# A change to a kernel

A Trainium2 kernel in raw Bass. Each change is traced through the code before it is run; then its result is given, and at the end why.

## The inputs

From the reference program:

~~~python
kernel_name = 'mk_adaln_ffn_d2_seqx_r4_2459a0'
~~~

The reference program's inputs, by name, type and shape:

~~~text
x: float32 [2, 1024, 256]
itok_Sx32_0_1023: int32 [1024, 32]
condB_uprev: float32 [2]
itok_B_0_15: int32 [2]
mask_SxS_bk0: bool [1024, 1024]
mask_Sx32_bk1: bool [1024, 32]
L0_cond_Wq: float32 [256, 256]
L0_cond_bq: float32 [256]
L0_cond_Wk: float32 [256, 256]
L0_cond_bk: float32 [256]
L0_cond_Wv: float32 [256, 256]
L0_cond_bv: float32 [256]
L0_cond_Wo: float32 [256, 256]
L0_cond_bo: float32 [256]
L0_ffn_w1: float32 [256, 1024]
L0_ffn_b1: float32 [1024]
L0_ffn_w2: float32 [1024, 256]
L0_ffn_b2: float32 [256]
L1_cond_fc1_w: float32 [1024, 256]
L1_cond_fc1_b: float32 [1024]
L1_cond_fc2_w: float32 [192, 1024]
L1_cond_fc2_b: float32 [192]
L1_cond_experts_w: float32 [16, 64, 1024]
L1_cond_experts_b: float32 [16, 64]
L1_ffn_router_w: float32 [8, 256]
L1_ffn_expert_weights: float32 [8, 256, 256]
~~~

## The kernel

This version passes the check below. Parts that the changes do not touch are left out, as marked.

~~~python
import concourse.bass as bass
from concourse import mybir
from contextlib import ExitStack
import numpy as np
F32 = mybir.dt.float32
F32R = mybir.dt.float32r
F16 = mybir.dt.float16
BF16 = mybir.dt.bfloat16
I32 = mybir.dt.int32
U8 = mybir.dt.uint8
U32 = mybir.dt.uint32
ALU = mybir.AluOpType
ACT = mybir.ActivationFunctionType
AX = mybir.AxisListType
P = 128
B, S, D, H = 2, 1024, 256, 16
DH = D // H
K_SPARSE = 32
N = B * S
KD = D // P
WIDTH = 1024
KW = WIDTH // P
# ... lines 23 to 26 left out
GROUPS = H // HG
# ... lines 28 to 36 left out
QC = 512
CHUNKS = N // QC
TT_ = QC // P
UNITS = B * GROUPS
# ... lines 41 to 47 left out
EXPERTS_AT = (9, 13, 17, 21, 25)
# ... lines 49 to 56 stand in the diff
STEPS = 8
# ... lines 58 to 60 left out
FILLS = 2 * UNITS
# ... lines 62 to 72 left out
        self.T = keys
# ... lines 74 to 84 left out
def bass_adaln_ffn(nc, io, out, spread, room, made):
    ctx = ExitStack()
    with ctx:
        def sb(name, shape, dt, at=ctx):
            return at.enter_context(nc.sbuf_tensor(name, shape, dt))
        def sem(name):
            return ctx.enter_context(nc.semaphore(name))
# ... lines 92 to 94 left out
        attT = sb("attT", [P, KD, N], F32)
        cols = sb("cols", [P, 20], F32)
# ... lines 97 to 100 left out
        psG = ctx.enter_context(nc.psum_tensor("psG", [P, 2, 512], F32))
        psS = ctx.enter_context(nc.psum_tensor("psS", [P, 2, 512], F32))
        psO = ctx.enter_context(nc.psum_tensor("psO", [P, 2, 512], F32))
        psM = ctx.enter_context(nc.psum_tensor("psM", [P, 2, 512], F32))
# ... lines 105 to 118 left out
        L = {k: sem("ld_" + k) for k in ("cst", "ramp", "x0", "x1", "wqkv", "bqkv", "idx", "entries", "u", "small", "cols", "mask", "far", "far0", "far1")}
        s = {k: sem(k) for k in ("consts_ready", "idx_ready", "lam_exp", "self_setup", "greatest", "greatest_full",
                                 "flag_ready", "attention_done")}
        ATTENTION_SEMS = (
# ... lines 123 to 131 left out
        FEW_SEMS = (
            "cleared", "consts", "ones", "bc_full", "bc_out", "eq_ready", "eq_used", "proj_full", "proj_out", "kv_out",
            "w_out", "turned_full", "neg_out",
# ... lines 135 to 145 stand in the diff
                                           ALU.add, ALU.mult).then_inc(s["idx_ready"], 1)
# ... lines 147 to 155 left out
            nc.vector.tensor_scalar(lam[:, 5, :], lam[:, 2, :], -1.0, 1.0, ALU.mult, ALU.add).then_inc(s["self_setup"], 1)
# ... lines 157 to 166 left out
        def setup_tensor(pe):
            pe.wait_ge(s["greatest"], 1)
            pe.wait_ge(L["cst"], 16)
            nc.tensor.transpose(psM[0:1, 0, 0:P], flags[:, 0:1], ident).then_inc(s["greatest_full"], 1)
# ... lines 171 to 179 left out
            nc.scalar.activation(lam[:, 1, :], lam[:, 0, :], ACT.Exp, scale=-ALPHA).then_inc(s["lam_exp"], 1)
# ... lines 181 to 187 stand in the diff
                self.VA = sb("few_VA", [P, B, NT, H * VC], F32, at)
# ... lines 189 to 199 left out
                    self.EQ = sb("few_EQ", [P, EQ_RING, S], F16, place)
# ... lines 201 to 226 left out
            def due(self):
                n_jobs = UNITS * JOBS
                for t in range(-LEAD, n_jobs + LAG + 20):
# ... lines 230 to 240 left out
                    if (t + 3) % HALF == 0 and 1 <= (t + 3) // HALF < FILLS:
                        yield "fill", (t + 3) // HALF
                    for tt in range(NT):
# ... lines 244 to 251 stand in the diff
                        yield "query_rows", (t - 4) // 2
                    for half in range(2):
                        after = n - 6 - half
# ... lines 255 to 273 left out
            def query_halves(self, f):
                u, half = divmod(f, 2)
# ... lines 276 to 278 left out
            def misc_order(self):
                order = []
                for what, i in [*self.opening(), *self.due()]:
                    if what == "project" and i >= B * (NT + NQ) - LATE_TILES:
                        order.append(("proj_out", i))
                    if what == "guard_keys" and i % 2 == 0:
                        order += [("qg_out", i), ("qg_out", i + 1), ("kt_out", i // 2)]
                    if what == "score_keys":
# ... lines 287 to 292 stand in the diff
                        order += [("at_out", 2 * i), ("at_out", 2 * i + 1)]
                return order
            def misc_bank(self, name, i):
                return psM[:, self.bank_of[name, i], :]
            def prepare(self):
                order = self.misc_order()
                self.order = order
                self.bank_of = {key: n % 2 for n, key in enumerate(order)}
            def pool(self, pool):
# ... lines 302 to 307 left out
                for what, i in [*self.opening(), *self.due()]:
# ... lines 309 to 315 left out
                    if what == "split_keys":
                        for b in range(B):
                            pool.wait_ge(self.s["k_copied"], b + 1)
                            k, ka = self.key_parts(b)
                            nc.gpsimd.tensor_tensor(ka[:, :, 16:32], k, ka[:, :, 0:16].bitcast(F32),
                                                    ALU.subtract).then_inc(self.s["ka_ready"], 1)
# ... lines 322 to 324 left out
            def tensor(self, pe):
                order = self.order
                at = {key: n for n, key in enumerate(order)}
                tiles = list(self.projected_tiles())
# ... lines 329 to 335 stand in the diff
                pe.wait_ge(s["idx_ready"], 1)
                pe.wait_ge(self.s["consts"], 2)
                for what, i in self.opening():
                    if what == "spread":
                        flat = self.spread_bank(i)[:, :, :].rearrange("p a b -> p (a b)")
# ... lines 341 to 347 left out
                    if what == "project":
# ... lines 349 to 360 left out
                        w0, w1 = (0, D) if is_q else (D, 3 * D)
# ... lines 362 to 365 left out
                    if what == "count":
                        k, tt = divmod(i, NT)
                        pe.wait_ge(self.s["eq_ready"], 4 * (i + 1))
                        bank = psS if tt else psG
# ... lines 370 to 380 left out
                    if what == "turn_counts":
# ... lines 382 to 384 left out
                        flat = psO[:, :, :].rearrange("p a b -> p (a b)")
                        for m in range(HALF):
                            for tt in range(NT):
                                a = m * FEW_KEYS + tt * P
                                q0 = (i * HALF + m) * P
                                mm = nc.tensor.matmul(flat[:, a:a + P], self.W[:, tt, q0:q0 + P], self.identb[:, :],
                                                      start=True, stop=True)
# ... lines 392 to 397 stand in the diff
                            pe.wait_ge(self.s["s_exp"], 2 * JOBS * UNITS)
                        dense_tensor(pe, jobs[i:i + 1])
# ... lines 400 to 499 left out
            def act(self, act):
# ... lines 501 to 503 left out
                for what, i in [*self.opening(), *self.due()]:
# ... lines 505 to 509 left out
                    if what == "counted":
                        for tt in range(NT):
                            act.wait_ge(self.s["eq_used"], STEPS * NT - NT + 1 + tt)
                            bank = psS if tt else psG
                            nc.scalar.copy(self.W[:, tt, :], bank[:, :, :].rearrange("p a b -> p (a b)")).then_inc(self.s["w_out"], 1)
                    if what == "copy_keys":
                        act.wait_ge(self.s["cleared"], 4)
                        act.wait_ge(self.s["kv_out"], B * NT)
                        for b in range(B):
                            k, ka = self.key_parts(b)
                            nc.scalar.copy(ka[:, :, 0:16], k).then_inc(self.s["k_copied"], 1)
                            mm = nc.scalar.copy(ka[:, :, 32:48], k)
                        mm.then_inc(self.s["k_twice"], 1)
                    if what == "fill":
# ... lines 524 to 527 left out
                            act.wait_ge(self.s["qa_full"], (i - SLOTS + 1) * HALF // 2)
# ... lines 529 to 534 stand in the diff
                        act.wait_ge(self.s["at_out"], 2 * 2)
                        act.wait_ge(self.s["q_lo"], FILLS)
                        attention_hi(act, 0)
                    if what == "ahead":
                        if i == 0:
                            act.wait_ge(self.s["g_scores"], 2 * JOBS * UNITS)
                            act.wait_ge(L["cols"], 16)
# ... lines 542 to 588 left out
                    if what in ("take0", "take1"):
                        half = int(what[-1])
# ... lines 591 to 594 left out
                    if what == "turn":
                        b, half = divmod(i, GROUPS // 2)
# ... lines 597 to 603 left out
            def vector(self, dve):
# ... lines 605 to 625 left out
                for what, i in self.opening():
# ... lines 627 to 643 left out
                    if what == "turn_counts":
                        dve.wait_ge(self.s["turned_full"], i + 1)
# ... lines 646 to 655 stand in the diff
                            dve.wait_ge(self.s["qa_full"], (f - SLOTS) * HALF // 2 + st // 2 + 1)
                        if i == 0:
                            dve.wait_ge(self.s["cleared"], 4)
                        for p in range(2):
                            dve.wait_ge(self.s["g_scores"], 2 * i + p + 1)
# ... lines 661 to 667 stand in the diff
                        pr = Pr[:, i % JOBS, :]
# ... lines 669 to 675 stand in the diff
                        dve.wait_ge(self.s["on_full"], 2 * i + 2)
                        ps = psM[:, :, :].rearrange("p k n -> p (k n)").rearrange("p (q h w) -> p q h w", h=HG, w=VW)
# ... lines 678 to 682 left out
                                                ALU.mult).then_inc(self.s["on_out"], 2)
# ... lines 684 to 690 stand in the diff
                self.QG = sb("QG" + tag, [P, 2, sh.SQ], F32R, at)
                self.KT = sb("KT" + tag, [P, sh.T], F32, at)
# ... lines 693 to 839 left out
            def tensor(self, pe):
                sh = self.sh
                log = []
                def misc(kind, n):
                    if len(log) >= 2:
                        pe.wait_ge(self.s[log[-2][0]], log[-2][1] + 1)
                    log.append((kind, n))
                    return psM[:, len(log) % 2, :]
                pe.wait_ge(L["cst"], 16)
                def project(n):
                    if n >= 4:
                        pe.wait_ge(self.s["proj_out"], n - 3)
                    if n < B * sh.NT:
                        b, tt = divmod(n, sh.NT)
                        w0, w1 = D, 3 * D
                    else:
                        b, tt = divmod(n - B * sh.NT, S // P)
                        w0, w1 = 0, D
# ... lines 858 to 864 left out
                for c in range(sh.NC):
# ... lines 866 to 898 left out
                    for what, i in self.due(c):
                        u = i // JOBS
                        if what == "guard_keys":
                            b, g = divmod(i, GROUPS)
                            ug = u0 + i
                            half = ug // 2
# ... lines 905 to 953 left out
                        if what == "score":
# ... lines 955 to 958 left out
                            flat = psS[:, :, :].rearrange("p a b -> p (a b)")
# ... lines 960 to 1003 left out
            def act(self, act):
                sh = self.sh
                mi = 0
                def misc():
                    nonlocal mi
                    mi += 1
                    return psM[:, mi % 2, :]
                for c in range(sh.NC):
# ... lines 1012 to 1024 left out
                    for what, i in self.due(c):
# ... lines 1026 to 1037 left out
                        if what == "guard_keys" and i % 2 == 0:
                            ug = u0 + i
                            half = ug // 2
# ... lines 1041 to 1100 left out
                        if what == "turn":
                            hg = u0 // 2 + i
                            b, half = divmod(i, GROUPS // 2)
# ... lines 1104 to 1250 left out
        class Split:
# ... lines 1252 to 1260 stand in the diff
        hT = Split("hT", [KW, QC])
        fc1 = Split("fc1", [KD, WIDTH])
        x1 = Split("x1", [KD, QC])
# ... lines 1264 to 1287 left out
        share = sb("share", [P, SORTED, 2, TT_], F32)
# ... lines 1289 to 1295 stand in the diff
        with ExitStack() as blocks:
            block_rows = sb("block_rows", [P, ROW_RING, ROW], F32, blocks)
            blockT = Split("blockT", [SPLIT_RING, KD, P], blocks)
# ... lines 1299 to 1301 left out
        staged = sb("staged", [P, 2, 1024], F32)
# ... lines 1303 to 1319 left out
        def flat(w, n0, n):
            out = []
            for part in (w.hi, w.lo):
                a = part[:]
                if len(a.shape) == 3:
                    a = a.rearrange("p a b -> p (a b)")
                elif len(a.shape) == 4:
                    a = a.rearrange("p a b c -> p (a b c)")
# ... lines 1328 to 1337 stand in the diff
        for b in range(B):
            late.append((f"Wc{b}", flat(WcB, b * 1024, 1024), [("fc2b", b)]))
        for h in range(KD * NE * D // 1024):
# ... lines 1341 to 1347 stand in the diff
            stage_loads[i % 2] += 16 * (2 if loads[0][0] == "fc2b" else 1)
# ... lines 1349 to 1355 stand in the diff
                if loads[0] == "fc2b":
                    st = st.rearrange("p (k o) -> p k o", o=P)
                    sp.dma_start(st[:, :, 0:P - PART], io["fc2b"]).then_inc(LD[f"ld_stage{i % 2}"], 16)
                    sp.dma_start(st[:, :, P - PART:P], io["experts"][:, bass.ds(eid[loads[1]], 1), :, :].rearrange(
                        "p a k o -> p (a k) o")).then_inc(LD[f"ld_stage{i % 2}"], 16)
                else:
                    sp.dma_start(st[:, 0:loads[2]], io[loads[0]][:, loads[1]:loads[1] + loads[2]]).then_inc(
                        LD[f"ld_stage{i % 2}"], 16)
        def split_hi(act, which):
            for i in which:
                act.wait_ge(LD[f"ld_stage{i % 2}"], load_values[i])
                hi = pieces[i][1][0]
                nc.scalar.copy(hi, staged[:, i % 2, 0:hi.shape[1]]).then_inc(LD["w_hi"], 1)
        def split_lo(engine, eng, which):
            for i in which:
                eng.wait_ge(LD["w_hi"], i + 1)
                hi, lo = pieces[i][1]
                engine.tensor_tensor(lo, staged[:, i % 2, 0:hi.shape[1]], hi.bitcast(F32),
# ... lines 1374 to 1380 stand in the diff
        rows_sem = [sem(f"block_in{i}") for i in range(ROW_RING)]
        out_sem = [sem(f"block_sent{i}") for i in range(ROW_RING)]
        back_sem = [sem(f"back{i}") for i in range(SORTED)]
# ... lines 1384 to 1397 stand in the diff
                    if c:
                        yield from jobs_of("rows", c - 1, range(TT // 2), "act")
                    yield from jobs_of("h", c, range(1, KW // 2), "act")
# ... lines 1401 to 1405 left out
                if c < CHUNKS:
                    yield from jobs_of("y", c, range(1), "dve")
                    if c:
                        yield from jobs_of("rank", c - 1, range(1), "dve")
# ... lines 1410 to 1417 stand in the diff
                        for i in range(BLOCKS + BLOCK_AHEAD):
                            if i < BLOCKS:
                                yield from jobs_of("turned", c, range(i, i + 1), "dve")
# ... lines 1421 to 1435 left out
                        yield "mix", i, 0, "", 0
# ... lines 1437 to 1443 stand in the diff
            return number["router", c, 0] if c < SORTED else number["experts", c, TT * 5 - 1]
        def mm3(ps, w, a, start, stop):
            nc.tensor.matmul(ps, w[0], a[1], start=start, stop=False)
            nc.tensor.matmul(ps, w[1], a[0], start=False, stop=False)
            return nc.tensor.matmul(ps, w[0], a[0], start=False, stop=stop)
        def parts(t, *at):
            return t.hi[at], t.lo[at]
        ALL = slice(None)
        pe_regs = []
        def dense_tensor(pe, part):
            def bank(e, n):
                if n >= 4:
                    pe.wait_ge(d["a_out" if e == "act" else "v_out"], n - 3)
                return (ABANK if e == "act" else VBANK)[n % 4]
            whole = set()
            def weights(name):
                if name not in whole:
                    whole.add(name)
                    for st in range(2):
                        pe.wait_ge(LD[f"w_lo{st}"], (ready_at[name] + 1 - st) // 2)
            block_expert = []
            for stage, c, i, e, n in part:
# ... lines 1466 to 1468 left out
                cols_ = slice(i * P, i * P + P)
# ... lines 1470 to 1489 left out
                if stage == "sorted":
# ... lines 1491 to 1496 left out
                    pe.wait_ge(d["v_out"], number["turned", c, i] + 1)
                    of = bass.ds(block_expert[i % REGS], D)
# ... lines 1499 to 1519 stand in the diff
                    for k in range(KD):
                        mm = mm3(ps, parts(fc1, ALL, k, cols_), parts(x1, ALL, k, ALL), k == 0, k == KD - 1)
                if stage == "c":
                    weights(f"Wc{c * QC // S}")
                    for k in range(KW):
                        pe.wait_ge(d["parts"], split_no["gelu", c, k])
                        w = parts(WcA, ALL, k, ALL) if i == 0 else parts(WcB, ALL, c * QC // S, k, ALL)
                        mm = mm3(ps, w, parts(hT, ALL, k, ALL), k == 0, k == KW - 1)
                if stage == "router":
# ... lines 1529 to 1532 left out
                    for t in range(TT):
                        o = ps[:, t * 2 * NE:(t + 1) * 2 * NE]
                        for k in range(KD):
                            hi, lo = parts(cT, ALL, k, slice(t * P, t * P + P))
# ... lines 1537 to 1548 left out
                mm.then_inc(d["a_full" if e == "act" else "v_full"], 1)
        LATE_AT = (("y", 0, 0), ("y", 0, 0), ("y", 0, 1), ("gelu", 0, 4), ("c", 0, 0), ("c", 0, 1), ("c", 1, 0), ("c", 1, 1),
                   ("c", 2, 0))
# ... lines 1552 to 1560 stand in the diff
                if stage == "y" and i == 0 and c + 1 < CHUNKS:
# ... lines 1562 to 1564 left out
                if stage == "rank":
                    act.wait_ge(d["shared"], c + 1)
                    act.wait_ge(d["a_out"], number["base", c, TT - 1] + 1)
# ... lines 1568 to 1589 left out
                if stage == "rows":
                    if c and i == 0:
                        act.wait_ge(d["scattered"], 16 * 2 * TT * c)
                    nc.scalar.copy(crow[:, 2 * i:2 * i + 2, 0:D], ps.rearrange("p (t e) -> p t e", e=D)).then_inc(d["a_out"], 1)
                    continue
                if stage == "base":
                    if i == 0:
                        act.wait_ge(d["at_lo"], c + 1)
                    nc.scalar.copy(kept(c, i), ps[:, 0:D]).then_inc(d["a_out"], 1)
                    continue
# ... lines 1600 to 1608 stand in the diff
                    nc.scalar.activation(v, ps, ACT.Gelu, bias=f1b[:, i:i + 1]).then_inc(d["a_out"], 1)
                    split_hi(act, late_at(stage, c, i))
                if stage == "c":
                    if c == 0 and i == 0:
                        act.wait_ge(L["small"], 16 * 7)
                    nc.scalar.activation(v, ps, ACT.Identity,
                                         bias=cbias[:, c * QC // S, i:i + 1]).then_inc(d["a_out"], 1)
                    split_hi(act, late_at(stage, c, i))
        split_of_act = []
        for stage, c, i, e, n in jobs:
            if e == "act":
# ... lines 1620 to 1626 stand in the diff
            attention_lo(pool, 1)
            for c in range(SORTED):
                if c + 2 < CHUNKS:
                    attention_lo(pool, c + 2)
                pool.wait_ge(d["a_out"], number["rows", c, TT // 2 - 1] + 1)
# ... lines 1632 to 1651 left out
        def dense_vector(dve, part, links):
# ... lines 1653 to 1658 left out
            def split(tile, v, at):
                link(nc.vector.tensor_copy(tile.hi[at], v))
                settle()
                nc.vector.tensor_tensor(tile.lo[at], v, tile.hi[at].bitcast(F32), ALU.subtract).then_inc(d["parts"], 1)
# ... lines 1663 to 1696 left out
            for stage, c, i, e, n in part:
# ... lines 1698 to 1715 left out
                if (stage, c, i) == ("y", 0, 0):
                    dve.wait_ge(LD["ld_rw"], 16)
                    link(nc.vector.tensor_copy(rw[:, :, 0, :], rw_in[:, :, :]))
                    settle()
                    nc.vector.tensor_tensor(rw[:, :, 1, :], rw_in[:, :, :], rw[:, :, 0, :].bitcast(F32),
                                            ALU.subtract).then_inc(d["rw_ready"], 1)
# ... lines 1722 to 1731 stand in the diff
                        split(hT, v, at)
                    if stage == "gelu":
                        if i == 0:
# ... lines 1735 to 1744 stand in the diff
                ps = VBANK[n % 4]
                split_lo(nc.vector, dve, late_at(stage, c, i))
                dve.wait_ge(d["v_full"], n + 1)
                if stage == "y":
                    if i == 0:
                        dve.wait_ge(LD["ld_residual"], 16 * (c + 1))
                        if c:
                            dve.wait_ge(d["a_full"], number["gelu", c - 1, KW - 1] + 1)
                            dve.wait_ge(d["a_full"], number["base", c - 1, TT - 1] + 1)
# ... lines 1754 to 1763 left out
                    nc.vector.tensor_tensor(lg[:, :, :], both[:, :, 0, :], lg[:, :, :], ALU.add).then_inc(d["v_out"], 1)
# ... lines 1765 to 1862 left out
        def clear_rows(sp):
            for i in range(NE + 1):
                at = slice(i * ROOM, min((i + 1) * ROOM, BLANK))
                sp.dma_start(room[at, :].rearrange("(p r) e -> p (r e)", p=P),
                             io["blank"][at, :].rearrange("(p r) e -> p (r e)", p=P)).then_inc(d["cleared_rows"], 16)
        block = ctx.enter_context(nc.Block())
        @block.sync
        def _(sp):
            sp.dma_start(idx4[:, :], io["idx4"]).then_inc(L["idx"], 16)
            sp.dma_start(msk4[:, :], io["msk4"]).then_inc(L["idx"], 16)
            sp.dma_start(lam[:, 0, :], io["u"]).then_inc(L["u"], 16)
            sp.dma_start(cst[:, :], io["consts"]).then_inc(L["cst"], 16)
            sp.dma_start(small[:, 0:2], io["expert_id"]).then_inc(L["small"], 16)
            sp.dma_start(xT[:, :, 0:S], io["xT"][:, :, 0:S]).then_inc(L["x0"], 16)
            sp.wait_ge(s["idx_ready"], 1)
# ... lines 1878 to 1883 stand in the diff
            def loads(att):
                if not att.dense:
                    for f, (first, end) in enumerate(FAR):
                        for j in range(4):
                            rows_ = spread.rearrange("(i j) n -> j i n", j=4)[j:j + 1, first:end, :]
                            sp.dma_start(att.idxb[32 * j:32 * j + 32, first:end, :],
# ... lines 1890 to 1897 stand in the diff
                sp.dma_start(idm[:, :, :], io["idm"]).then_inc(L["entries"], 16)
                sp.dma_start(iota16[:, :], io["ramp"]).then_inc(L["ramp"], 16)
                for c in range(att.sh.NC):
                    if c:
                        sp.wait_ge(att.s["bias_exp"], B * c)
# ... lines 1903 to 1912 stand in the diff
                sp.dma_start(cbias[:, b, 0:1], io["cshared"][:, 0:1], allow_slow_non_contiguous=True).then_inc(L["small"], 16)
                sp.dma_start(cbias[0:64, b, 1:2], io["cshared"][0:64, 1:2], allow_slow_non_contiguous=True).then_inc(L["small"], 16)
            for b in range(B):
                sp.dma_start(cbias[64:128, b, 1:2],
                             io["eb"][bass.ds(eid[b], 1), :].rearrange("a p -> p a"), allow_slow_non_contiguous=True).then_inc(L["small"], 16)
            load_pieces(sp, LATE[0:2], eid)
            sp.wait_ge(s["attention_done"], 1)
            sp.dma_start(rw_in[:, :, :], io["rw"]).then_inc(LD["ld_rw"], 16)
            sp.dma_start(x1T[:, :, :], io["xT"][:, :, 0:QC]).then_inc(LD["ld_residual"], 16)
            sp.dma_start(earlier_expert.rearrange("p e f -> p (e f)"), io["order"][:, 0:64]).then_inc(d["ld_order"], 16)
# ... lines 1923 to 1975 left out
        def _(pool):
# ... lines 1977 to 1985 left out
        def _(pe):
            setup_tensor(pe)
            pe_regs.extend(pe.alloc_register(f"block_expert{j}") for j in range(REGS))
            def work(att):
# ... lines 1990 to 1995 stand in the diff
        @block.scalar
        def _(act):
            setup_act(act)
            def work(att):
                att.act(act)
# ... lines 2001 to 2006 stand in the diff
                act.wait_ge(s["attention_done"], 1)
                dense_act(act, jobs[len(AHEAD_AT):])
            either(act, work)
        @block.vector
        def _(dve):
            setup_dve(dve)
            def work(att):
# ... lines 2014 to 2023 stand in the diff
# ... lines 2024 to 2044 left out
def kernel(x, itok_Sx32_0_1023, condB_uprev, itok_B_0_15, mask_SxS_bk0, mask_Sx32_bk1, L0_cond_Wq, L0_cond_bq,
# ... lines 2046 to 2050 left out
    def rows(a):
        a = np.asarray(a)
        return np.ascontiguousarray(a.reshape(a.shape[0] // P, P, -1).transpose(1, 0, 2))
# ... lines 2054 to 2061 left out
    A = np.asarray
    fc2b = np.zeros((2, P), np.float32)
    fc2b.reshape(-1)[0:SHARED] = A(L1_cond_fc2_b)
    arrays = {
# ... lines 2066 to 2078 left out
        "expert_id": np.ascontiguousarray(A(itok_B_0_15).reshape(1, B)),
        "cols": np.ascontiguousarray(np.concatenate(
# ... lines 2081 to 2088 stand in the diff
        "fc2a": np.ascontiguousarray(rows(A(L1_cond_fc2_w).T)[:, :, 0:P]).reshape(P, -1),
        "fc2b": np.ascontiguousarray(rows(A(L1_cond_fc2_w).T)[:, :, P:SHARED]),
        "experts": np.ascontiguousarray(A(L1_cond_experts_w).transpose(2, 0, 1).reshape(KW, P, 16, PART).transpose(1, 2, 0, 3)),
# ... lines 2092 to 2095 left out
    io = {k: nc.dram_tensor(k + "_dram", v.shape, mybir.dt.from_np(v.dtype), kind="ExternalInput").ap()
          for k, v in arrays.items()}
    out = nc.dram_tensor(_OUT, (N, D), F32, kind="ExternalOutput").ap()
    spread = nc.dram_tensor("entries_by_query", (K_SPARSE, S), F16, kind="Internal").ap()
# ... lines 2100 to 2104 left out
~~~

## The check

Each version is built for the chip and then run in the instruction-level simulator with its race detector on. The run must end, and the outputs must be finite and agree with the reference within bounds. A version can fail by a data race, a semaphore race, a deadlock, NaN or inf, wrong values, a read of memory that it has not written, or a refusal by the build. The simulator fills memory that was never written with NaN and refuses most reads of bytes that still belong to an earlier tile. The race detector takes semaphore waits and drains, with what follows from them, as order. Queue order serves between TensorE's matmuls and transposes, except in the row-tile case below; on another engine it does not order a compute instruction's write after an earlier compute instruction's read, whatever the distance. It also counts as data races, when nothing orders them, two engines on one PSUM bank and 32-partition quadrant, reads included; two matmuls from different row tiles of one tiling mode into one bank and quadrant; and two Pool instructions in which different Q7 cores both read or both write the same 16 partitions, the cores being counted from each operand's start partition. A wait on an engine's compute instruction covers its earlier compute instructions. Most reads of SBUF or PSUM bytes last written under another tensor's name are refused, padding included.

## Change 1, to the kernel above

~~~diff
--- before.py
+++ after.py
@@ -49,8 +49,11 @@
 OF_POOL = (3, 8, 13, 18, 23, 28)
 OF_ACT = (4, 10, 16, 22, 27)
 NUMBER = {"_pool": len(OF_POOL), "_act": len(OF_ACT), "_dve": K_SPARSE - len(OF_POOL) - len(OF_ACT)}
-AHEAD_AT = (1, 1, 4, 6)
-EARLY_HI, EARLY_LO = (4, 5, 19, 27, 35), (12, 12, 21)
+AHEAD_AT = (1, 2, 4)
+FUSED_AT = (13, 21, 29, 45, 46)
+FUSED = len(FUSED_AT)
+EARLY_HI = (56, 57)
+HALVES_FIRST = 3
 LAG = 12
 C_ID, C_HM, C_E8, C_KEY, C_SUM, C_END = 0, 128, 136, 144, 152, 184
 NT, NQ = FEW_KEYS // P, S // P
@@ -135,11 +138,7 @@
             "qg_full", "qg_out", "kt_full", "kt_out", "kg_ready", "k_copied", "k_twice", "ka_ready", "ka_full", "kp_out",
             "q_hi", "q_lo", "g_scores", "g_max", "qa_full", "qat_out", "s_scores", "s_exp", "s_prob",
             "pv_done", "ot_out", "on_full", "recip", "on_out", "at_full", "at_out")
-        way_sems = {}
-        def way_sem(name):
-            if name not in way_sems:
-                way_sems[name] = sem("way_" + name)
-            return way_sems[name]
+        way_sems = [sem(f"way{i}") for i in range(max(len(ATTENTION_SEMS), len(FEW_SEMS)))]
         def setup_dve(dve):
             dve.wait_ge(L["idx"], 32)
             nc.vector.scalar_tensor_tensor(idxm[:, :], idx4[:, :], 1.0, msk4[:, :].bitcast(U8),
@@ -181,7 +180,7 @@
         class Few:
             dense = False
             def __init__(self, at):
-                self.s = {k: way_sem(k) for k in FEW_SEMS}
+                self.s = dict(zip(FEW_SEMS, way_sems))
                 self.identb = sb("few_identb", [P, P], BF16, at)
                 self.sum16 = sb("few_sum16", [P, 32], F16, at)
                 self.Kn = sb("few_Kn", [P, B, NT, D], F32, at)
@@ -244,8 +243,14 @@
                         ahead = n + LEAD - tt
                         if ahead % JOBS == 0 and 0 <= ahead // JOBS < UNITS:
                             yield "score_keys", ahead // JOBS * NT + tt
+                    if t - 1 in FUSED_AT:
+                        yield "fuse_hi", FUSED_AT.index(t - 1)
                     if 0 <= t < n_jobs:
                         yield "guard", t
+                    if t in FUSED_AT:
+                        yield "fuse", FUSED_AT.index(t)
+                    if t - 1 in FUSED_AT:
+                        yield "fuse_lo", FUSED_AT.index(t - 1)
                     if 1 <= n <= n_jobs:
                         yield "weigh", n - 1
                     if t >= 4 and t % 2 == 0 and (t - 4) // 2 < n_jobs // 2:
@@ -287,6 +292,8 @@
                         order.append(("kp_out", i))
                     if what == "query_rows":
                         order.append(("qat_out", i))
+                    if what == "fuse":
+                        order.append(("fuse_out", i))
                     if what == "norm":
                         order += [("on_out", 2 * i), ("on_out", 2 * i + 1)]
                     if what == "turn":
@@ -329,7 +336,8 @@
                 def misc(name, i):
                     n = at[name, i]
                     if n >= 2:
-                        pe.wait_ge(self.s[order[n - 2][0]], order[n - 2][1] + 1)
+                        before, k = order[n - 2]
+                        pe.wait_ge((d if before == "fuse_out" else self.s)[before], k + 1)
                     return self.misc_bank(name, i)
                 PROJ = [psO[:, 0, :], psO[:, 1, :], psM[:, 0, :], psM[:, 1, :]]
                 pe.wait_ge(s["consts_ready"], 1)
@@ -392,6 +400,8 @@
                         mm.then_inc(self.s["turned_full"], 1)
                 for what, i in self.due():
                     u = i // JOBS
+                    if what == "fuse":
+                        fuse_tensor(pe, i, misc("fuse_out", i))
                     if what == "ahead":
                         if i == 0:
                             pe.wait_ge(self.s["g_max"], 2 * JOBS * UNITS)
@@ -529,6 +539,8 @@
                         q, qa = self.query_halves(i)
                         nc.scalar.copy(qa[:, :, :, 0:16], q)
                         nc.scalar.copy(qa[:, :, :, 16:32], q).then_inc(self.s["q_hi"], 1)
+                    if what == "fuse_hi":
+                        fuse_act(act, i, self.misc_bank("fuse_out", i))
                     if what == "guard":
                         split_hi(act, [k for k, at in enumerate(EARLY_HI) if at == i])
                     if what == "first_input":
@@ -646,10 +658,8 @@
                         nc.vector.tensor_scalar(Mneg[:, i * S:(i + 1) * S], psO[:, :, :].rearrange("p a b -> p (a b)"),
                                                 0.0, -BIG, ALU.is_equal, ALU.mult).then_inc(self.s["neg_out"], 1)
                 for what, i in self.due():
-                    if what == "ahead" and i < KD:
-                        if i == 0:
-                            dve.wait_ge(self.s["q_lo"], FILLS)
-                        dense_vector(dve, jobs[i:i + 1], i)
+                    if what == "fuse_lo":
+                        fuse_vector(dve, i, self.misc_bank("fuse_out", i))
                     if what == "guard":
                         f, st = divmod(i, HALF)
                         if f >= SLOTS and st % 2 == 0:
@@ -661,7 +671,6 @@
                             nc.vector.tensor_reduce(self.Qa[:, f % SLOTS, st, 2 * p:2 * p + 2, 48],
                                                     self.guard_bank(i)[0][:, p, :].rearrange("p (h t) -> p h t", h=2), AX.X,
                                                     ALU.max, negate=True).then_inc(self.s["g_max"], 1)
-                        split_lo(nc.vector, dve, [k for k, at in enumerate(EARLY_LO) if at == i])
                     if what == "weigh":
                         r = (i % JOBS) // HG
                         dve.wait_ge(self.s["s_exp"], 2 * (i + 1))
@@ -669,7 +678,7 @@
                         nc.vector.scalar_tensor_tensor(pr, pr, FMAX, self.W[:, r, :], ALU.min,
                                                        ALU.mult).then_inc(self.s["s_prob"], 1)
                         if i == UNITS * JOBS - 2:
-                            split_lo(nc.vector, dve, range(3, len(early)))
+                            split_lo(nc.vector, dve, EARLY)
                     if what == "norm":
                         if i >= 2 and i % 2 == 0:
                             dve.wait_ge(self.s["at_full"], i // 2 * 2)
@@ -684,7 +693,7 @@
         class Attention:
             def __init__(self, sh, tag, at):
                 self.sh = sh
-                self.s = {k: way_sem(k) for k in ATTENTION_SEMS}
+                self.s = dict(zip(ATTENTION_SEMS, way_sems))
                 self.nd = self.np = self.na = 0
                 self.Kn = sb("Kn" + tag, [P, B, sh.NT, D], F32, at)
                 self.VA = sb("VA" + tag, [P, B, sh.NT, H * VC], F32, at)
@@ -1252,9 +1261,9 @@
             def __init__(self, name, shape, at=ctx):
                 self.hi = sb(name + "_hi", [P] + shape, F32R, at)
                 self.lo = sb(name + "_lo", [P] + shape, F32R, at)
+        aT = Split("aT", [KD, QC])
+        V = sb("V", [P, 3, QC], F32)
         cT = Split("cT", [KD, QC])
-        aoT = Split("aoT", [KD, QC])
-        V = sb("V", [P, 3, QC], F32)
         WcB = Split("WcB", [B, KW, P])
         ew = [Split(f"ew{k}", [NE * D]) for k in range(KD)]
         WcA = Split("WcA", [KW, P])
@@ -1289,7 +1298,9 @@
         if nc.sbuf_base < attention_end:
             sb("gap", [P, (attention_end - nc.sbuf_base + 3) // 4], F32)
         with ExitStack() as first_layers:
-            Wo = Split("Wo", [KD, D], first_layers)
+            Wo = sb("Wo", [P, KD, D], F32, first_layers)
+            b1 = sb("b1", [P, KW], F32, first_layers)
+            sb("spare", [P, KD * D - KW], F32, first_layers)
             w1 = Split("w1", [KD, WIDTH], first_layers)
             w2 = Split("w2", [KW, D], first_layers)
             first_layers_end = nc.sbuf_base
@@ -1328,10 +1339,8 @@
                 out.append(a[:, n0:n0 + n])
             return out
         early, late = [], []
-        early.append(("Wo", flat(Wo, 0, 512), [("WoT", 0, 512)]))
-        for name, w in (("w1", w1), ("w2", w2)):
-            for h in range(2):
-                early.append((name, flat(w, h * 1024, 1024), [(name, h * 1024, 1024)]))
+        for h in range(2):
+            early.append(("w2", flat(w2, h * 1024, 1024), [("w2", h * 1024, 1024)]))
         for h in range(2):
             late.append(("fc1", flat(fc1, h * 1024, 1024), [("fc1", h * 1024, 1024)]))
         late.append(("Wc0", flat(WcA, 0, 1024), [("fc2a", 0, 1024)]))
@@ -1341,7 +1350,7 @@
             late.append(("ew", flat(ew[h // 2], h % 2 * 1024, 1024), [("ew", h * 1024, 1024)]))
         pieces = early + late
         ready_at = {name: i + 1 for i, (name, _, _) in enumerate(pieces)}
-        LD = {k: sem(k) for k in ("ld_stage0", "ld_stage1", "w_hi", "w_lo0", "w_lo1", "ld_rw", "ld_residual")}
+        LD = {k: sem(k) for k in ("ld_wo", "ld_w1", "ld_stage0", "ld_stage1", "w_hi", "w_lo0", "w_lo1", "ld_rw", "ld_residual")}
         stage_loads = [0, 0]
         load_values = []
         for i, (_, _, loads) in enumerate(pieces):
@@ -1349,7 +1358,9 @@
             load_values.append(stage_loads[i % 2])
         def load_pieces(sp, which, eid):
             for i in which:
-                if i >= 2:
+                if i < 2:
+                    sp.wait_ge(d["fuse_full"], FUSED)
+                else:
                     sp.wait_ge(LD[f"w_lo{i % 2}"], i // 2)
                 st = staged[:, i % 2, :]
                 name, loads = pieces[i][0], pieces[i][2][0]
@@ -1374,7 +1385,7 @@
                                      ALU.subtract).then_inc(LD[f"w_lo{i % 2}"], 1)
         EARLY, LATE = range(len(early)), range(len(early), len(pieces))
         d = {k: sem(k) for k in (
-            "a_full", "a_out", "v_full", "v_out", "parts", "at_hi", "at_lo",
+            "fuse_full", "fuse_out", "fuse_hi", "a_full", "a_out", "v_full", "v_out", "parts", "at_hi", "at_lo",
             "rt_exp", "rt_sub", "rw_ready", "self_dense", "stored0", "stored1",
             "ld_order", "cleared_rows", "picked", "placed", "tailed", "scattered", "blocks_known", "block_hi", "mixed",
             "stored_mixed", "shared", "pw_added")}
@@ -1384,14 +1395,46 @@
         TT = QC // P
         ABANK = RING
         VBANK = [psO[:, 0, :], psO[:, 1, :], psM[:, 0, :], psM[:, 1, :]]
-        bo, b1, b2, f1b = cols[:, 0:2], cols[:, 2:10], cols[:, 10:12], cols[:, 12:20]
+        bo, b1_in, b2, f1b = cols[:, 0:2], cols[:, 2:10], cols[:, 10:12], cols[:, 12:20]
+        def load_fused(sp):
+            sp.dma_start(Wo[:, :, :], io["Wo"]).then_inc(LD["ld_wo"], 16)
+            sp.dma_start(staged[:, :, :], io["w1"]).then_inc(LD["ld_w1"], 16)
+        def fused_part(i):
+            k, half = divmod(i, 2)
+            return slice(k * P, k * P + P), (slice(None), k, slice(512 * half, 512 * half + 512)), slice(512 * half, 512 * half + 512)
+        def fuse_tensor(pe, i, ps):
+            if i == 0:
+                pe.wait_ge(LD["ld_wo"], 16)
+                pe.wait_ge(LD["ld_w1"], 16)
+            if i < FUSED - 1:
+                rows_, _, cols_ = fused_part(i)
+                for o in range(KD):
+                    mm = nc.tensor.matmul(ps, Wo[:, o, rows_], staged[:, o, cols_], start=(o == 0), stop=(o == KD - 1))
+            else:
+                pe.wait_ge(L["cols"], 16)
+                for k in range(KW):
+                    for o in range(KD):
+                        mm = nc.tensor.matmul(ps[:, k:k + 1], staged[:, o, k * P:k * P + P], bo[:, o:o + 1],
+                                              start=(o == 0), stop=(o == KD - 1))
+            mm.then_inc(d["fuse_full"], 1)
+        def fuse_act(act, i, ps):
+            if i < FUSED - 1:
+                act.wait_ge(d["fuse_full"], i + 1)
+                nc.scalar.copy(w1.hi[fused_part(i)[1]], ps).then_inc(d["fuse_hi"], 1)
+        def fuse_vector(dve, i, ps):
+            if i < FUSED - 1:
+                dve.wait_ge(d["fuse_hi"], i + 1)
+                w = fused_part(i)[1]
+                nc.vector.tensor_tensor(w1.lo[w], ps, w1.hi[w].bitcast(F32), ALU.subtract).then_inc(d["fuse_out"], 1)
+            else:
+                dve.wait_ge(d["fuse_full"], FUSED)
+                nc.vector.tensor_tensor(b1[:, :], ps[:, 0:KW], b1_in, ALU.add).then_inc(d["fuse_out"], 1)
         def dense_jobs():
             n = {"act": 0, "dve": 0}
             def jobs_of(stage, c, which, eng):
                 for i in which:
                     yield stage, c, i, eng, n[eng]
                     n[eng] += 1
-            yield from jobs_of("ao", 0, range(KD), "act")
             for c in range(CHUNKS + 1):
                 if c < CHUNKS:
                     yield from jobs_of("h", c, range(1), "act")
@@ -1410,8 +1453,6 @@
                     yield from jobs_of("y", c, range(1, KD), "dve")
                     if c == SORTED:
                         yield "blocks", c, 0, "", 0
-                    if c + 1 < CHUNKS:
-                        yield from jobs_of("ao", c + 1, range(KD), "act")
                     yield from jobs_of("gelu", c, range(KW), "act")
                     yield from jobs_of("c", c, range(KD), "act")
                     if c == SORTED:
@@ -1437,7 +1478,7 @@
         jobs = list(dense_jobs())
         split_no = {}
         for stage, c, i, e, n in jobs:
-            if stage in ("ao", "h", "y", "gelu", "c"):
+            if stage in ("h", "y", "gelu", "c"):
                 split_no[stage, c, i] = len(split_no) + 1
         number = {(stage, c, i): n for stage, c, i, e, n in jobs}
         def read_last(c):
@@ -1499,21 +1540,28 @@
                     for k in range(KD):
                         mm = mm3(ps[:, 0:D], parts(blockT, ALL, i % SPLIT_RING, k, ALL), parts(ew[k], ALL, of),
                                  k == 0, k == KD - 1)
-                if stage == "ao":
-                    weights("Wo")
+                if stage == "h":
+                    if n == 0:
+                        pe.wait_ge(d["fuse_out"], FUSED)
                     pe.wait_ge(d["at_lo"], c + 1)
                     for k in range(KD):
-                        mm = mm3(ps, parts(Wo, ALL, k, cols_), parts(cT, ALL, k, ALL), k == 0, k == KD - 1)
-                if stage == "h":
-                    weights("w1")
-                    pe.wait_ge(d["parts"], split_no["ao", c, KD - 1])
-                    for k in range(KD):
-                        mm = mm3(ps, parts(w1, ALL, k, cols_), parts(aoT, ALL, k, ALL), k == 0, k == KD - 1)
+                        mm = mm3(ps, parts(w1, ALL, k, cols_), parts(aT, ALL, k, ALL), k == 0, k == KD - 1)
                 if stage == "y":
                     weights("w2")
                     for k in range(KW):
                         pe.wait_ge(d["parts"], split_no["h", c, k])
                         mm = mm3(ps, parts(w2, ALL, k, cols_), parts(hT, ALL, k, ALL), k == 0, k == KW - 1)
+                if stage == "gelu" and i < HALVES_FIRST:
+                    if i == 0:
+                        weights("fc1")
+                        for k in range(KD):
+                            pe.wait_ge(d["parts"], split_no["y", c, k])
+                            for j in range(HALVES_FIRST):
+                                mm = mm3(bank(e, n + j), parts(fc1, ALL, k, slice(j * P, j * P + P)), parts(x1, ALL, k, ALL),
+                                         k == 0, k == KD - 1)
+                                if k == KD - 1:
+                                    mm.then_inc(d["a_full"], 1)
+                    continue
                 if stage == "gelu":
                     weights("fc1")
                     pe.wait_ge(d["parts"], split_no["y", c, KD - 1])
@@ -1552,9 +1600,9 @@
         def late_at(stage, c, i):
             return [LATE[k] for k, at in enumerate(LATE_AT) if at == (stage, c, i)]
         def attention_hi(act, c):
-            if c >= 2:
-                act.wait_ge(d["v_full"], read_last(c - 2) + 1)
-            nc.scalar.copy(cT.hi[:, :, :], attT[:, :, c * QC:(c + 1) * QC]).then_inc(d["at_hi"], 1)
+            if c:
+                act.wait_ge(d["a_full"], number["h", c - 1, KW - 1] + 1)
+            nc.scalar.copy(aT.hi[:, :, :], attT[:, :, c * QC:(c + 1) * QC]).then_inc(d["at_hi"], 1)
         def dense_act(act, part):
             for stage, c, i, e, n in part:
                 ps = ABANK[n % 4]
@@ -1600,9 +1648,9 @@
                 if n >= 3:
                     act.wait_ge(d["parts"], split_of_act[n - 3])
                 v = V[:, n % 3, :]
-                if stage == "ao":
-                    nc.scalar.activation(v, ps, ACT.Identity, bias=bo[:, i:i + 1]).then_inc(d["a_out"], 1)
                 if stage == "h":
+                    if n == 0:
+                        act.wait_ge(d["fuse_out"], FUSED)
                     nc.scalar.activation(v, ps, ACT.Relu, bias=b1[:, i:i + 1]).then_inc(d["a_out"], 1)
                     split_hi(act, late_at(stage, c, i))
                 if stage == "gelu":
@@ -1620,7 +1668,7 @@
                 split_of_act.append(split_no.get((stage, c, i)) or split_of_act[-1])
         def attention_lo(pool, c):
             pool.wait_ge(d["at_hi"], c + 1)
-            nc.gpsimd.tensor_tensor(cT.lo[:, :, :], attT[:, :, c * QC:(c + 1) * QC], cT.hi[:, :, :].bitcast(F32),
+            nc.gpsimd.tensor_tensor(aT.lo[:, :, :], attT[:, :, c * QC:(c + 1) * QC], aT.hi[:, :, :].bitcast(F32),
                                     ALU.subtract).then_inc(d["at_lo"], 1)
         def dense_pool(pool):
             pool.wait_ge(s["attention_done"], 1)
@@ -1722,10 +1770,6 @@
                 if e == "act":
                     dve.wait_ge(d["a_out"], n + 1)
                     v = V[:, n % 3, :]
-                    if stage == "ao":
-                        if c and i == 0:
-                            dve.wait_ge(d["a_full"], number["h", c - 1, KW - 1] + 1)
-                        split(aoT, v, at)
                     if stage == "h":
                         if c and i == 0:
                             dve.wait_ge(d["a_full"], number["c", c - 1, KD - 1] + 1)
@@ -1735,10 +1779,8 @@
                             dve.wait_ge(d["v_full"], number["y", c, KD - 1] + 1)
                         split(hT, v, at)
                     if stage == "c":
-                        if i == 0:
-                            dve.wait_ge(d["a_full"], number["ao", min(c + 1, CHUNKS - 1), KD - 1] + 1)
-                            if c:
-                                dve.wait_ge(d["v_full"], read_last(c - 1) + 1)
+                        if i == 0 and c:
+                            dve.wait_ge(d["v_full"], read_last(c - 1) + 1)
                         split(cT, v, at)
                     split_lo(nc.vector, dve, late_at(stage, c, i))
                     continue
@@ -1878,6 +1920,7 @@
             sp.dma_start(spread.rearrange("s (q n) -> (s q) n", n=S // 4), idxm[:, :]).then_inc(L["far"], 16)
             sp.dma_start(wqkv, io["wqkv"]).then_inc(L["wqkv"], 16)
             sp.dma_start(bqkv, io["bqkv"]).then_inc(L["bqkv"], 16)
+            sp.dma_start(cols[:, :], io["cols"]).then_inc(L["cols"], 16)
             sp.wait_ge(L["far"], 16)
             def second_x():
                 sp.dma_start(xT[:, :, S:N], io["xT"][:, :, S:N]).then_inc(L["x1"], 16)
@@ -1890,8 +1933,9 @@
                                          rows_.to_broadcast([32, end - first, S])).then_inc(L[f"far{f}"], 16)
                         if f == 0:
                             second_x()
+                    load_fused(sp)
+                    clear_rows(sp)
                     load_pieces(sp, EARLY, None)
-                    clear_rows(sp)
                     return
                 second_x()
                 sp.dma_start(idx, io["idx"]).then_inc(L["entries"], 16)
@@ -1903,10 +1947,10 @@
                     sp.dma_start(att.maskT[:, :].rearrange("p (t q) -> p t q", q=att.sh.SQ // 4),
                                  io["maskT"][:, :, c * att.sh.SQ // 4:(c + 1) * att.sh.SQ // 4]).then_inc(L["mask"], 16)
                 sp.wait_ge(s["attention_done"], 1)
+                load_fused(sp)
+                clear_rows(sp)
                 load_pieces(sp, EARLY, None)
-                clear_rows(sp)
             either(sp, loads)
-            sp.dma_start(cols[:, :], io["cols"]).then_inc(L["cols"], 16)
             sp.wait_ge(L["small"], 16)
             eid = [sp.value_load(small[0:1, b:b + 1], min_val=0, max_val=15) for b in range(B)]
             for b in range(B):
@@ -1990,6 +2034,10 @@
                 att.tensor(pe)
                 pe.wait_ge(s["attention_done"], 1)
                 if att.dense:
+                    for i in range(FUSED):
+                        if i >= 2:
+                            pe.wait_ge(d["fuse_out"], i - 1)
+                        fuse_tensor(pe, i, psM[:, i % 2, :])
                     dense_tensor(pe, jobs[0:len(AHEAD_AT)])
                 dense_tensor(pe, jobs[len(AHEAD_AT):])
             either(pe, work)
@@ -2001,6 +2049,8 @@
                 if att.dense:
                     act.wait_ge(s["attention_done"], 1)
                     attention_hi(act, 0)
+                    for i in range(FUSED):
+                        fuse_act(act, i, psM[:, i % 2, :])
                     split_hi(act, EARLY)
                     act.wait_ge(L["cols"], 16)
                     dense_act(act, jobs[0:len(AHEAD_AT)])
@@ -2014,10 +2064,10 @@
                 att.vector(dve)
                 dve.wait_ge(s["attention_done"], 1)
                 if att.dense:
-                    for i in range(KD):
-                        dense_vector(dve, jobs[i:i + 1], i)
+                    for i in range(FUSED):
+                        fuse_vector(dve, i, psM[:, i % 2, :])
                 dve.wait_ge(L["cols"], 16)
-                dense_vector(dve, jobs[KD:], KD)
+                dense_vector(dve, jobs, 0)
             either(dve, work)
 _OUT = "out_dram"
 def _consts():
@@ -2081,8 +2131,8 @@
             [column(L0_cond_bo), column(L0_ffn_b1), column(L0_ffn_b2), column(L1_cond_fc1_b)], axis=1)),
         "cshared": np.ascontiguousarray(fc2b.T),
         "eb": A(L1_cond_experts_b),
-        "WoT": rows(A(L0_cond_Wo).T).reshape(P, -1),
-        "w1": rows(L0_ffn_w1).reshape(P, -1),
+        "Wo": rows(L0_cond_Wo),
+        "w1": rows(L0_ffn_w1),
         "maskT": rows(np.ascontiguousarray(A(mask_SxS_bk0).T).view(np.int32)),
         "w2": rows(L0_ffn_w2).reshape(P, -1),
         "fc1": rows(A(L1_cond_fc1_w).T).reshape(P, -1),
~~~

### Trace

1. Hunks in order.
 - Constants: AHEAD_AT has 3 entries; FUSED_AT, FUSED = 5, HALVES_FIRST are new; EARLY_HI changes to (56, 57); EARLY_LO goes.
 - way_sems become positional, shared by Few and Attention.
 - due() yields fuse_hi, fuse, fuse_lo; misc_order gains fuse_out; PE misc() looks in d for it.
 - PE, ACT and DVE of Few call fuse_*; DVE loses its ahead work, the q_lo wait and the guard-time split_lo.
 - SBUF order is aT, V, cT (aoT gone); Wo is one F32 tensor plus b1 and spare.
 - Early pieces are w2 only; load_pieces waits on fuse_full; semaphores ld_wo, ld_w1, fuse_full, fuse_out, fuse_hi are new.
 - fuse functions appear, ao jobs vanish, h reads aT with fused w1, the first three gelu jobs are computed k-outer.
 - attention_hi/lo use aT; aT and cT waits change; DMA order on SP changes; the dense branch gets fuse loops; host arrays Wo and w1 change layout.

2. Does the algebra hold? Before, ao used lhsT = Wo.T[in, out]. Now `matmul(ps, Wo[:, o, rows_], staged[:, o, cols_])` sums over out: Wo[out, in] * w1[out, w], which is Wo.T @ w1, with 128 input rows of block k on partitions. It lands in `w1.hi[:, k, 512*half:...]`: i=0 gives k=0 cols 0..511, i=3 gives k=1 cols 512..1023. `rows(L0_cond_Wo)` is [128,2,256] and `rows(L0_ffn_w1)` is [128,2,1024], equal to Wo and staged. The bias pass gives column k = w1 block k transposed times bo, plus b1_in. Values are right.

3. PSUM in the bias pass: 8 columns, each with its own start in one bank. The Trainium skill's PSUM page says `first_mm` clears bits of the whole bank, not data. Column k is complete (o=0, then o=1) before column k+1 starts, so nothing is lost. Outputs are 512 fp32, one bank. DVE has one PSUM input in each fuse op. All operands are legal.

4. Who writes before each read? Wo and staged: load_fused, PE waits 16 on each. cols: PE waits `L["cols"]` before pass 4; DVE reads b1_in after fuse_full >= 5, so it inherits that. b1: written by DVE, ACT waits `fuse_out` >= 5 at h n == 0, PE likewise for w1. ACT reads the bank before DVE through fuse_hi, so no two readers meet there.

5. Is staged overwritten while PE reads it? Pieces 0 and 1 wait `fuse_full` >= FUSED, the fifth matmul batch. Piece 2 waits w_lo0 >= 1. The parity of every piece moves by 5-2 = 3, but load_values, weights() and w_lo are all computed from i. LATE has 2+1+2+4 = 9 pieces, matching the nine LATE_AT entries.

6. Does SP or DVE deadlock? SP sits on fuse_full until PE reaches t=46; ACT needs the pieces at guard 56 and 57; DVE does both los at weigh 62, as `UNITS * JOBS - 2`. With 64 jobs, as H=16 and the shapes imply, 46 < 56 < 62. clear_rows and cols now come before the blocking wait. No cycle.

7. The misc ring: can PE wait for a fuse_out that DVE cannot reach? Fuse 3 at t=45, fuse 4 at t=46. If fuse 3 is two entries back, PE needs fuse_out >= 4, given by DVE after guard 46. PE issues guard 46 before fuse 4, and ACT's fuse_hi 3 stands ahead of guard 46, so it closes. After fuse 4, query_rows at t=46 needs the entry before fuse 4, and the next entry needs fuse_out >= 5 from t=47. A block would require one more misc entry crowded in before guard 47; that schedule is partly left out, so nothing shown makes it happen.

8. Does parity matter? `bank_of` is n % 2, and five inserted entries shift later ones. Fuses at 13, 21, 29 and then 45, 46 leave some norms with an odd shift. DVE's norm reads `psM[:, :, :]` whole in natural bank order, after on_full >= 2i+2. If PE's norm picks the half's bank through misc, the halves would swap and give finite wrong values; if it writes bank = half, nothing changes but the waits. Those PE lines are left out, so this stays an open risk. ACT and DVE fuse reads use misc_bank and so follow the shift.

9. SBUF overlay: Wo 2048 + b1 32 + spare 2016 = 4096 bytes, equal to the old Split of 2*2048. V (6 KiB) now starts at the old aoT, bytes 8 KiB on; cT moves to 14 KiB. The removed DVE line `dve.wait_ge(self.s["q_lo"], FILLS)` guarded aoT there. The new first writer is ACT at ahead 0, and ACT has passed `act.wait_ge(self.s["q_lo"], FILLS)` in first_input, and a_full, which follows PE's g_max and s_exp waits. cT is written only by DVE after attention_done. The removed guard is thus replaced.

10. V ring: ahead jobs are h 0, 1, 2 on slots 0..2, and `if n >= 3` makes job 3 wait for split 0, done by `dense_vector(dve, jobs, 0)` after attention_done. Three ahead jobs never need DVE. links restarts at 0 consistently, since no earlier splits took links.

11. aT reuse: attention_hi(c) waits a_full for the last h of c-1. PE had waited at_lo for that chunk, so Pool's read of aT.hi is covered too. Pool's lo waits at_hi. Removing the ao wait and read_last(c-2) is sound because cT no longer carries attention; cT still waits read_last(c-1).

12. gelu k-outer: at i=0, banks n, n+1, n+2 are distinct of the four; bank() waits a_out up to n-1, earlier jobs only. Each bank gets start at k=0 and stop at k=1 with one a_full each, three in order; the `continue` skips the general increment for all three. y splits k=0 and k=1 are waited. Counts match.

13. way_sems: only one of the two branches runs, so a shared index meets increments of one class only. Dense branch: fuse i waits fuse_out >= i-1 on bank i%2; i=4 waits 3, which frees bank 0. It closes.

14. Weighing: no certain fault. The riskiest new access is V on the old query bytes, closed by ACT's q_lo wait; the remaining doubt is bank parity of norm in hidden lines, which would show as wrong values. A pass is expected.

Verdict before the run: it passes the check (chance of passing: 66 in 100).

### Result

The version failed with a data race.

~~~text
RaceCondition: Single-core race (core 0)
WRITE(Wo) without proper synchronization with prior op READ(few_EQ) which is PE instruction #35, but this WRITE is only synchronized with PE instructions through #1. The current op is SDMA packets on HWDGE queue of SP (qSPDynamicHW) engines 0,1,2,3,4,5,6,7,8,9,10,11,12,13,14,15 (#19 on engine 0).
Prior Instruction I-3001 :  PE Matmult out=[dt.float32@psG_set+32768:[[1024, 32], [1, 512]]] in=[dt.float16@few_EQ_set+1024:[[8192, 128], [1, 512]], dt.float16@few_sum16_set:[[32, 128], [1, 32]]] start_tensor_calc=True stop_tensor_calc=False tile_size=(128, 32) tile_position=(0, 32) 
Current Instruction I-85 :  SP DMACopy out=[dt.float32@Wo_set:[[512, 128], [1, 512]]] in=[dt.float32@Wo_dram_set:[[512, 128], [1, 512]]] queue=qSPDynamicHW mode=Copy oob_is_err=True cce_op=AluOpType.bypass single_packet=False ant_dge_precooked=True  update:S[ld_wo]+=16
~~~

## Trying a fix

The message sets the SP DMA of `load_fused` writing `Wo` against PE instruction #35, a count matmul reading `few_EQ`; the write is ordered only after PE's #1. `Wo` lies on bytes that the few branch first uses for `few_EQ`. Formerly ACT wrote them from `staged`, from guard 4 on, past its `eq_used` waits. The change makes `load_fused(sp)` write `Wo` straight after the `FAR` loads are issued, with no wait on their readers. Step 9 compared sizes, not this new, earlier writer. SP has to wait until the opening's readers are done. `eq_used` at `STEPS * NT` would likely cover the counts; `g_max` at 2 also covers DVE's opening and the wider `staged` load. The dense call already follows `attention_done`.

~~~diff
--- before.py
+++ after.py
@@ -1934,4 +1934,5 @@
                         if f == 0:
                             second_x()
+                    sp.wait_ge(att.s["g_max"], 2)
                     load_fused(sp)
                     clear_rows(sp)
~~~

Guard 0's second `g_max` follows PE's guard scores, which PE issues after every count matmul, so both loads come after the `few_EQ` reads. No cycle appears: `second_x` and the `FAR` loads stand before the wait, and the first fused matmul comes only at t=13. Later `g_max` increments follow on the same engine. The remaining risk is step 8's bank parity in left-out norm lines, or another overlay that the first race hid. Chance of passing: 77 in 100.

The patched version passed the check.

The run confirms the forecast: the race is gone, no cycle arose and no second fault appeared; it was not run on a chip. The wait cures the fault and keeps the whole change. It adds some order: the `Wo` and `w1` loads, and `clear_rows` behind them, no longer overlap few's opening and guard 0. A wait for `eq_used` at `STEPS * NT` would be narrower; that was not run. The PE lines that raise `g_scores` for guard 0 are left out, so the order of its scores after the counts was taken from the loop structure; the clean run agrees with it.

## Why change 1 failed

The rule that decides the case is in the Trainium skill's architecture page: unsynchronised concurrent access to the same memory is a real hazard. Its DMA page adds that DMA engines wait on no semaphore, so the order has to come from a wait on the issuing sequencer, here SP. Before the change the DMAs of the early pieces filled only `staged`, and ACT's place behind "counted" protected the bytes. A chip could count with weight bytes, or a later EQ write could spoil `Wo` (not run).

The trace in hindsight. Step 9 stopped short at "Wo 2048 + b1 32 + spare 2016 = 4096 bytes, equal to the old Split". The sum is right, but equal size was taken as equal safety, while the writer changed.

For `Wo`, step 4 checked only that PE waits for `ld_wo` before reading, never who used those bytes earlier. `few_EQ` is allocated in a separate `place`, and nothing printed puts it below `attention_end`, where the `gap` would keep the layers clear of it, so the overlay had to be asked about.

Step 8's doubt about norm's banks, and step 7's about a crowded trip, did not come true: the patched version keeps those lines and only adds a wait on SP. Step 14 was wrong to expect a pass: it named V on the old query bytes as the riskiest new access, but that was the DMA into `Wo`. The counts of step 5 stand. Step 10's "never need DVE" holds for the V ring alone: the first ahead job waits for `fuse_out`, which DVE raises.

To carry over. When the writing of a tensor that overlays earlier scratch moves to another engine or DMA queue, check that the new writer is ordered, directly or through other waits, after the scratch's last reads and writes; the old writer's waits do not carry over.
